# A change to a kernel

A Trainium2 kernel in Tile for eight cores. Each change is traced through the code before it is run; then its result is given, and at the end why.

## The reference

~~~python
import numpy as np
import jax
import jax.numpy as jnp
def _softmax(x, axis=-1):
    return jax.nn.softmax(x, axis=axis)
def _gelu(x):
    return jax.nn.gelu(x, approximate=True)
def _silu(x):
    return jax.nn.silu(x)
def _sigmoid(x):
    return jax.nn.sigmoid(x)
def _layernorm(x, axis=-1, eps=1e-05):
    m = jnp.mean(x, axis=axis, keepdims=True)
    v = jnp.var(x, axis=axis, keepdims=True)
    return (x - m) / jnp.sqrt(v + eps)
def _scatter_add(tgt, idx, src, axis=0):
    return tgt.at[idx].add(src)
def _segment_sum(src, seg, n):
    return jax.ops.segment_sum(src, seg, n)
kernel_name = 'mk_prb_d1_jaxref_r4_dbcecd'
def setup_float32(seed: int=0):
    np.random.seed(seed)
    _w = jnp.asarray
    def _L0_attn_setup():
        import jax, jax.numpy as jnp
        import numpy as np
        B, L, D_IN, D_OUT, H, WIN = (1, 512, 256, 256, 16, 64)
        D_H = D_OUT // H
        key = jax.random.key(0)
        ks = jax.random.split(key, 5)
        s = 0.02
        return {'x': jax.random.normal(ks[0], (B, L, D_IN), dtype=jnp.float32), 'Wq': jax.random.normal(ks[1], (D_IN, D_OUT), dtype=jnp.float32) * s, 'Wk': jax.random.normal(ks[2], (D_IN, D_OUT), dtype=jnp.float32) * s, 'Wv': jax.random.normal(ks[3], (D_IN, D_OUT), dtype=jnp.float32) * s, 'Wo': jax.random.normal(ks[4], (D_OUT, D_IN), dtype=jnp.float32) * s}
    _L0_attn_in = _L0_attn_setup()
    def _L0_ffn_setup():
        import jax, jax.numpy as jnp
        import numpy as np
        EPS = 1e-06
        LN_EPS = 1e-05
        def _absmean_core(W):
            gamma = jnp.mean(jnp.abs(W)) + EPS
            Ws = W / gamma
            Wq = jnp.sign(Ws) * jnp.minimum(jnp.round(jnp.abs(Ws)), 1.0)
            return (Wq, gamma)
        @jax.custom_vjp
        def absmean(W):
            return _absmean_core(W)[0]
        def _absmean_fwd(W):
            Wq, gamma = _absmean_core(W)
            return (Wq, gamma)
        def _absmean_bwd(gamma, g):
            return (g / gamma,)
        absmean.defvjp(_absmean_fwd, _absmean_bwd)
        def layernorm(x, w, b, eps=LN_EPS):
            mu = jnp.mean(x, axis=-1, keepdims=True)
            var = jnp.mean((x - mu) ** 2, axis=-1, keepdims=True)
            return (x - mu) * jax.lax.rsqrt(var + eps) * w + b
        key = jax.random.key(0)
        k1, k2, k3 = jax.random.split(key, 3)
        d, h = (256, 1024)
        B, T = (8, 512)
        return {'x': jax.random.normal(k1, (B, T, d), jnp.float32), 'W_fc': jax.random.normal(k2, (h, d), jnp.float32), 'ln_w': jnp.ones((h,), jnp.float32), 'ln_b': jnp.zeros((h,), jnp.float32), 'W_proj': jax.random.normal(k3, (d, h), jnp.float32)}
    _L0_ffn_in = _L0_ffn_setup()
    _d = {'L0_attn_x': _L0_attn_in['x'], 'L0_attn_Wq': _L0_attn_in['Wq'], 'L0_attn_Wk': _L0_attn_in['Wk'], 'L0_attn_Wv': _L0_attn_in['Wv'], 'L0_attn_Wo': _L0_attn_in['Wo'], 'L0_ffn_W_fc': _L0_ffn_in['W_fc'], 'L0_ffn_ln_w': _L0_ffn_in['ln_w'], 'L0_ffn_ln_b': _L0_ffn_in['ln_b'], 'L0_ffn_W_proj': _L0_ffn_in['W_proj']}
    _x0 = _d['L0_attn_x']
    _d['L0_attn_x'] = jax.random.normal(jax.random.fold_in(jax.random.key(0), 1), (8, 512, 256), dtype=_x0.dtype)
    del _x0
    return _d
def reference_float32(L0_attn_x, L0_attn_Wq, L0_attn_Wk, L0_attn_Wv, L0_attn_Wo, L0_ffn_W_fc, L0_ffn_ln_w, L0_ffn_ln_b, L0_ffn_W_proj):
    def _L0_attn_ref(x, Wq, Wk, Wv, Wo):
        import jax, jax.numpy as jnp
        import numpy as np
        B, L, D_IN, D_OUT, H, WIN = (1, 512, 256, 256, 16, 64)
        D_H = D_OUT // H
        Bx, Lx, _ = x.shape
        W = min(WIN, Lx)
        scale = D_H ** (-0.5)
        def split_heads(t):
            return t.reshape(Bx, Lx, H, D_H).transpose(0, 2, 1, 3)
        q = split_heads(x @ Wq)
        k = split_heads(x @ Wk)
        v = split_heads(x @ Wv)
        offsets = jnp.arange(W) - (W - 1)
        idx = jnp.arange(Lx)[:, None] + offsets[None, :]
        invalid = idx < 0
        idx = jnp.clip(idx, 0, Lx - 1)
        k_win = jnp.take(k, idx, axis=2)
        v_win = jnp.take(v, idx, axis=2)
        scores = jnp.einsum('bhld,bhlwd->bhlw', q, k_win) * scale
        scores = jnp.where(invalid[None, None, :, :], -jnp.inf, scores)
        attn = jax.nn.softmax(scores, axis=-1)
        ctx = jnp.einsum('bhlw,bhlwd->bhld', attn, v_win)
        ctx = ctx.transpose(0, 2, 1, 3).reshape(Bx, Lx, D_OUT)
        return ctx @ Wo
    def _L0_ffn_ref(x, W_fc, ln_w, ln_b, W_proj):
        import jax, jax.numpy as jnp
        import numpy as np
        EPS = 1e-06
        LN_EPS = 1e-05
        def _absmean_core(W):
            gamma = jnp.mean(jnp.abs(W)) + EPS
            Ws = W / gamma
            Wq = jnp.sign(Ws) * jnp.minimum(jnp.round(jnp.abs(Ws)), 1.0)
            return (Wq, gamma)
        @jax.custom_vjp
        def absmean(W):
            return _absmean_core(W)[0]
        def _absmean_fwd(W):
            Wq, gamma = _absmean_core(W)
            return (Wq, gamma)
        def _absmean_bwd(gamma, g):
            return (g / gamma,)
        absmean.defvjp(_absmean_fwd, _absmean_bwd)
        def layernorm(x, w, b, eps=LN_EPS):
            mu = jnp.mean(x, axis=-1, keepdims=True)
            var = jnp.mean((x - mu) ** 2, axis=-1, keepdims=True)
            return (x - mu) * jax.lax.rsqrt(var + eps) * w + b
        h = jnp.einsum('btd,hd->bth', x, absmean(W_fc))
        h = jax.nn.gelu(h, approximate=False)
        h = layernorm(h, ln_w, ln_b)
        return jnp.einsum('bth,dh->btd', h, absmean(W_proj))
    x = L0_attn_x
    xn = _layernorm(x, axis=-1)
    x = x + _L0_attn_ref(xn, L0_attn_Wq, L0_attn_Wk, L0_attn_Wv, L0_attn_Wo) + _L0_ffn_ref(xn, L0_ffn_W_fc, L0_ffn_ln_w, L0_ffn_ln_b, L0_ffn_W_proj)
    return x
_drawn_inputs = setup_float32
def setup_float32(seed=0):
    import zlib
    import numpy as np
    out = dict(_drawn_inputs(seed))
    spreads = {'L0_ffn_ln_w': (1.0, 0.2), 'L0_ffn_ln_b': (0.0, 0.1)}
    factors = {'L0_attn_Wq': 8.0, 'L0_attn_Wk': 8.0, 'L0_attn_Wv': 8.0, 'L0_attn_Wo': 8.0}
    for name, (base, spread) in spreads.items():
        noise = np.random.default_rng([zlib.crc32(name.encode()), seed]).standard_normal(out[name].shape)
        drawn = base * np.exp(spread * noise) if base else spread * noise
        out[name] = jnp.asarray(drawn.astype(out[name].dtype))
    for name, factor in factors.items():
        out[name] = (out[name] * factor).astype(out[name].dtype)
    return out
def setup_inputs():
    return {k: jnp.asarray(v).astype(jnp.bfloat16) for k, v in setup_float32(0).items()}
def reference(**inputs):
    out = reference_float32(**{k: v.astype(jnp.float32) for k, v in inputs.items()})
    return jax.tree.map(lambda v: v.astype(jnp.bfloat16), out)
~~~

## The kernel

This version passes the check below.

~~~python
import concourse.bass as bass
import concourse.tile as tile
from concourse import mybir
from concourse.libnrt import (
    PhysicalAddress,
    get_dma_mask_from_physical,
    logical_to_physical_core_id,
)
FP32 = mybir.dt.float32
BF16 = mybir.dt.bfloat16
ALU = mybir.AluOpType
ACTF = mybir.ActivationFunctionType
ENG = mybir.EngineType
ALL8 = ("core_a", "core_b", "hbm")
CHIP = [list(range(8))]
LO, HI = 1e-33, 1e33
def input_shard_spec():
    return {
        "L0_attn_x": (ALL8, None, None),
        "L0_ffn_W_fc": (ALL8, None),
        "L0_ffn_W_proj": (None, ALL8),
        "L0_ffn_ln_w": (ALL8,),
        "L0_ffn_ln_b": (ALL8,),
    }
def _root_of(arm):
    r = arm.logical % 8
    return logical_to_physical_core_id(arm.logical - r, arm.node_id_4, trn_type="TRN2")
def kernel(tc, ins, outs):
    nc = tc.nc
    out = outs[0]
    x = ins["L0_attn_x"]
    with (
        tc.sbuf_pool(name="const", bufs=1) as cp,
        tc.sbuf_pool(name="big", bufs=1) as bp,
        tc.sbuf_pool(name="work", bufs=4) as wp,
        tc.psum_pool(name="psc", bufs=2) as psc,
        tc.psum_pool(name="pmm", bufs=2) as pmm,
        tc.psum_pool(name="ppc", bufs=2) as ppc,
        tc.manual_schedule(engines={ENG.PE, ENG.Activation, ENG.DVE, ENG.Pool, ENG.SP}),
    ):
        x_sb = bp.tile([128, 4, 256], BF16, name="x_sb")
        xv = x[0].rearrange("(t p) d -> p t d", p=128)
        wfc = bp.tile([128, 256], BF16, name="wfc")
        wpj = bp.tile([128, 2, 128], BF16, name="wpj")
        W = {n: bp.tile([128, 2, 256], BF16, name=n) for n in ("Wq", "Wk", "Wv", "Wo")}
        lw2 = cp.tile([128, 2], BF16, name="lw2")
        def load_w(e, n):
            e.dma_start(out=W[n][:], in_=ins["L0_attn_" + n][:, :].rearrange("(c p) n -> p c n", p=128))
        nc.sync.dma_start(out=x_sb[:, 0:1], in_=xv[:, 0:1])
        nc.scalar.dma_start(out=x_sb[:, 1:2], in_=xv[:, 1:2])
        nc.scalar.dma_start(out=x_sb[:, 2:4], in_=xv[:, 2:4])
        nc.sync.dma_start(out=wfc[:], in_=ins["L0_ffn_W_fc"][:, :])
        nc.sync.dma_start(out=wpj[:], in_=ins["L0_ffn_W_proj"][:, :].rearrange("(c p) h -> p c h", p=128))
        load_w(nc.sync, "Wq")
        load_w(nc.sync, "Wk")
        load_w(nc.sync, "Wv")
        nc.sync.dma_start(out=lw2[:, 0:1], in_=ins["L0_ffn_ln_w"][:].unsqueeze(1))
        nc.sync.dma_start(out=lw2[:, 1:2], in_=ins["L0_ffn_ln_b"][:].unsqueeze(1))
        load_w(nc.sync, "Wo")
        wz = cp.tile([128, 512], BF16, name="wz")
        nc.vector.memset(wz[:], 0.0)
        ones = cp.tile([128, 128], BF16, name="ones")
        nc.vector.memset(ones[:], 1.0)
        zm = cp.tile([128, 64], BF16, name="zm")
        nc.vector.memset(zm[:], -20.0)
        hm_a = cp.tile([128, 2, 4], FP32, name="hm_a")
        nc.vector.memset(hm_a[:], 0.25)
        onesf = cp.tile([128, 128], FP32, name="onesf")
        nc.vector.memset(onesf[:], 1.0)
        eps5 = cp.tile([128, 1], FP32, name="eps5")
        nc.vector.memset(eps5[:], 1e-5)
        xnT = bp.tile([128, 2, 512], BF16, name="xnT")
        kT = bp.tile([128, 2, 576], BF16, name="kT")
        nc.vector.memset(kT[:, :, 0:64], 0.0)
        vt = bp.tile([128, 4, 2, 16, 17], BF16, name="vt")
        nc.vector.memset(vt[:, :, 1, :, 16:17], 1.0)
        nc.vector.memset(vt[0:64, 0, 0], 0.0)
        MW = 520
        mine = bp.tile([128, MW], BF16, name="mine")
        nc.vector.memset(mine[:, 512:MW], 1.0 / 1024)
        inv = cp.tile([128, 1], BF16, name="inv")
        nc.vector.memset(inv[:], 1.0 / 1024)
        tot1 = bp.tile([128, 2], FP32, name="tot1")
        tot8 = bp.tile([128, 8, 2], FP32, name="tot8")
        every = bp.tile([128, 8, MW], BF16, name="every")
        recv = [bp.tile([128, 8, 256], BF16, name=f"recv{t}") for t in range(4)]
        mhalf = cp.tile([128, 4], FP32, name="mhalf")
        nc.gpsimd.memset(mhalf[:], -0.5)
        ident = cp.tile([128, 128], BF16, name="ident")
        nc.gpsimd.affine_select(out=ident[:], in_=ones[:], pattern=[[-1, 128]], compare_op=ALU.is_equal,
                                fill=0.0, base=0, channel_multiplier=1)
        hm_b = cp.tile([128, 2, 4], FP32, name="hm_b")
        nc.gpsimd.affine_select(out=hm_b[:], in_=hm_a[:], pattern=[[-64, 2], [-16, 4]], compare_op=ALU.is_ge,
                                fill=0.0, base=0, channel_multiplier=1)
        hm_c = cp.tile([128, 2, 4], FP32, name="hm_c")
        nc.gpsimd.affine_select(out=hm_c[:], in_=hm_b[:], pattern=[[64, 2], [16, 4]], compare_op=ALU.is_ge,
                                fill=0.0, base=15, channel_multiplier=-1)
        mkT = cp.tile([128, 128], BF16, name="mkT")
        for r in range(2):
            p = slice(64 * r, 64 * r + 64)
            nc.gpsimd.affine_select(out=mkT[p, 0:64], in_=zm[p, :], pattern=[[1, 64]], compare_op=ALU.is_ge,
                                    fill=-1e30, base=-1, channel_multiplier=-1)
            nc.gpsimd.affine_select(out=mkT[p, 64:128], in_=zm[p, :], pattern=[[-1, 64]], compare_op=ALU.is_ge,
                                    fill=-1e30, base=0, channel_multiplier=1)
        with tc.collective(replica_groups=CHIP, shared_outs=[tot8[:], every[:]] + [r_[:, 1:8] for r_ in recv], sems=8) as cc:
            junkp = psc.tile([128, 2, 512], FP32, name="junkp", tag="sc")
            for k in range(8):
                nc.tensor.matmul(junkp[:, k % 2], ones[:], wz[:], start=True, stop=True)
            st = wp.tile([128, 4, 6], FP32, name="st")
            mv = wp.tile([128, 4, 2], FP32, name="mv")
            rs = wp.tile([128, 4], FP32, name="rs")
            xn = bp.tile([128, 4, 256], BF16, name="xn")
            hm = cp.tile([128, 4], FP32, name="hm")
            id2 = cp.tile([128, 64], BF16, name="id2")
            asum = wp.tile([128, 2], FP32, name="asum")
            junk = wp.tile([128, 256], BF16, name="junk")
            junk2 = wp.tile([128, 256], BF16, name="junk2")
            def bn(t):
                nc.vector.bn_stats(st[:, t], x_sb[:, t])
            def ag(t):
                nc.vector.bn_aggr(mv[:, t], st[:, t])
            ve = wp.tile([128, 4], FP32, name="ve")
            def rstd(t):
                nc.vector.tensor_scalar(ve[:, t:t + 1], mv[:, t, 1:2], 1e-5, None, ALU.add)
                nc.gpsimd.tensor_tensor(rs[:, t:t + 1], ve[:, t:t + 1], mhalf[:, 0:1], ALU.pow)
            def xnorm(t):
                nc.vector.tensor_scalar(xn[:, t], x_sb[:, t], mv[:, t, 0:1], rs[:, t:t + 1], ALU.subtract, ALU.mult)
            def xtr(t, n=1):
                pxt = pmm.tile([128, n, 2, 128], BF16, name="pxt", tag="mm")
                for k in range(n):
                    for c in range(2):
                        nc.tensor.transpose(pxt[:, k, c], xn[:, t + k, c * 128:(c + 1) * 128], ident[:])
                return pxt
            def xev(t, pxt, n=1):
                nc.scalar.copy(xnT[:, :, 128 * t:128 * (t + n)].rearrange("p c (k m) -> p k c m", m=128), pxt[:])
            nc.scalar.activation(junk[:], wfc[:], ACTF.Abs, accum_out=asum[:, 0:1])
            nc.scalar.activation(junk2[:], wpj[:].rearrange("p c h -> p (c h)"), ACTF.Abs, accum_out=asum[:, 1:2])
            nc.vector.tensor_tensor(hm[:], hm_c[:, 0], hm_c[:, 1], ALU.add)
            nc.vector.tensor_tensor(id2[:], ident[:, 0:64], ident[:, 64:128], ALU.add)
            bn(0)
            ag(0)
            rstd(0)
            bn(1)
            ag(1)
            rstd(1)
            xnorm(0)
            bn(2)
            xnorm(1)
            ag(2)
            rstd(2)
            bn(3)
            ag(3)
            rstd(3)
            xnorm(2)
            qm = bp.tile([128, 2, 8, 4, 64], BF16, name="qm")
            qT = bp.tile([128, 2, 512], BF16, name="qT")
            def proj_mm(w, hf, pool, tag):
                pq = pool.tile([128, 2, 256], FP32, name="p" + w, tag=tag)
                for g in range(2):
                    for c in range(2):
                        nc.tensor.matmul(pq[:, g], W[w][:, c, g * 128:(g + 1) * 128],
                                         xnT[:, c, 256 * hf:256 * hf + 256], start=c == 0, stop=c == 1)
                return pq
            def q_evac(pq, hf):
                nc.scalar.copy(qT[:, :, 256 * hf:256 * hf + 256], pq[:])
            def k_evac(pq, hf):
                nc.scalar.copy(kT[:, :, 64 + 256 * hf:320 + 256 * hf], pq[:])
            def q_mask(t, heads=(0, 1, 2, 3)):
                for i in heads:
                    nc.vector.tensor_scalar(qm[:, :, 2 * t:2 * t + 2, i, :],
                                            qT[:, :, 128 * t:128 * t + 128].rearrange("p g (b q) -> p g b q", q=64),
                                            hm[:, i:i + 1], None, ALU.mult)
            def v_mm(hf, pool, tag):
                pv = pool.tile([128, 2, 256], FP32, name="pv", tag=tag)
                for u in range(2):
                    t = 2 * hf + u
                    for c in range(2):
                        nc.tensor.matmul(pv[:, u], xnT[:, c, 128 * t:128 * t + 128], W["Wv"][:, c, :], start=c == 0, stop=c == 1)
                return pv
            def v_evac(pv, hf):
                ts = slice(2 * hf, 2 * hf + 2)
                (nc.vector.tensor_copy if hf else nc.scalar.copy)(vt[:, ts, 1, :, 0:16], pv[:].rearrange("p u (h d) -> p u h d", d=16))
                n = 2 - hf
                nc.sync.dma_start(out=vt[64:128, ts, 0], in_=vt[0:64, ts, 1])
                nc.sync.dma_start(out=vt[0:64, 2 * hf + 1:2 * hf + 1 + n, 0], in_=vt[64:128, 2 * hf:2 * hf + n, 1])
            def scores(n):
                t, g = divmod(n, 2)
                ps = psc.tile([128, 2, 4, 2, 64], FP32, name="ps", tag="sc")
                rows = [slice(0, 64), slice(64, 128)]
                for r in range(2):
                    nc.tensor.matmul(ps[:, r].rearrange("p i b q -> p (i b q)"), mkT[rows[r], :],
                                     id2[rows[r], :].unsqueeze(1).to_broadcast([64, 8, 64]),
                                     start=True, stop=False, tile_position=(64 * r, 0))
                for bb in range(2):
                    b = 2 * t + bb
                    for r in range(2):
                        nc.tensor.matmul(ps[:, r, :, bb, :], kT[rows[r], g, 64 * b:64 * b + 128], qm[rows[r], g, b],
                                         start=False, stop=bb == 1, tile_position=(64 * r, 0))
                return ps
            def expo(ps):
                pr = wp.tile([128, 8, 128], BF16, name="pr")
                nc.scalar.activation(pr[:].rearrange("p h q -> p (h q)"), ps[:].rearrange("p r i b q -> p (r i b q)"), ACTF.Exp)
                return pr
            pcs_ = {}
            def pvmm(n, pr):
                t, g = divmod(n, 2)
                if t > 0:
                    pc = ppc.tile([128, 8, 2, 17], FP32, name="pcw", tag="pc")
                    pcs_[t, g] = pc
                    for h in range(8):
                        nc.tensor.matmul(pc[:, h], pr[:, h], vt[:, t, :, g * 8 + h, :], start=True, stop=True)
                    return
                if g == 0:
                    pcs_[t] = ppc.tile([128, 2, 8, 17], FP32, name="pc", tag="pc")
                pc = pcs_[t]
                for h in range(8):
                    for bb in range(2):
                        nc.tensor.matmul(pc[64 * bb:64 * bb + 64, g, h, :], pr[:, h, 64 * bb:64 * bb + 64],
                                         vt[:, t, bb, g * 8 + h, :], start=True, stop=True, tile_position=(0, 64 * bb))
            cxs = {}
            cT = bp.tile([128, 4, 2, 128], BF16, name="cT")
            base = bp.tile([128, 4, 256], FP32, name="base")
            base2 = bp.tile([128, 4, 256], FP32, name="base2")
            xb = bp.tile([128, 2, 256], FP32, name="xb")
            rd = bp.tile([128, 4, 2, 8], FP32, name="rd")
            def norm_rd(t):
                nc.vector.reciprocal(rd[:, t], pcs_[t][:, :, :, 16])
            def norm_cx(t):
                cx = wp.tile([128, 2, 8, 16], BF16, name="cx")
                nc.vector.tensor_tensor(cx[:], pcs_[t][:, :, :, 0:16], rd[:, t].unsqueeze(3).to_broadcast([128, 2, 8, 16]), ALU.mult)
                cxs[t] = cx
            def norm(t):
                norm_rd(t)
                norm_cx(t)
            def rd_wide(t, g):
                nc.vector.reciprocal(rd[:, t, g], pcs_[t, g][:, :, 0, 16])
            def cx_wide(t, g):
                if g == 0:
                    cxs[t] = wp.tile([128, 2, 2, 8, 16], BF16, name="cxw")
                nc.vector.tensor_tensor(cxs[t][:, g].rearrange("p b h d -> p h b d"), pcs_[t, g][:, :, :, 0:16],
                                        rd[:, t, g].unsqueeze(2).unsqueeze(3).to_broadcast([128, 8, 2, 16]), ALU.mult)
            def ctr_wide(t, then=lambda: None):
                pt = pmm.tile([128, 2, 2, 64], FP32, name="ptw", tag="mm")
                for g in range(2):
                    for b in range(2):
                        nc.tensor.matmul(pt[:, g, b], cxs[t][:, g, b].rearrange("p h d -> p (h d)"),
                                         ident[:, 64 * b:64 * b + 64], start=True, stop=True)
                then()
                nc.vector.tensor_copy(cT[:, t].rearrange("p g (b q) -> p g b q", q=64), pt[:])
            def ctr(t):
                pt = pmm.tile([128, 2, 128], BF16, name="pt", tag="mm")
                for g in range(2):
                    nc.tensor.transpose(pt[:, g], cxs[t][:, g].rearrange("p h d -> p (h d)"), ident[:])
                nc.vector.tensor_copy(cT[:, t], pt[:])
            def wo(t):
                po = pmm.tile([128, 256], FP32, name="po", tag="mm")
                for c in range(2):
                    nc.tensor.matmul(po[:], cT[:, t, c], W["Wo"][:, c, :], start=c == 0, stop=c == 1)
                if t < 2:
                    nc.vector.tensor_tensor(base[:, t], po[:], x_sb[:, t], ALU.add)
                else:
                    nc.vector.tensor_tensor(base2[:, t], po[:], xb[:, t - 2], ALU.add)
            th = wp.tile([128, 2], FP32, name="th")
            nth = wp.tile([128, 2], FP32, name="nth")
            tern = {}
            ws = (wfc[:], wpj[:].rearrange("p c h -> p (c h)"))
            def thresholds(fill):
                nc.vector.tensor_reduce(th[:], tot8[:].rearrange("p r f -> p f r"), mybir.AxisListType.X, ALU.add)
                fill()
                nc.vector.tensor_scalar(nth[:], th[:], -0.5 / 262144.0, -0.5e-6, ALU.mult, ALU.add)
                nc.vector.tensor_scalar(th[:], th[:], 0.5 / 262144.0, 0.5e-6, ALU.mult, ALU.add)
            def ternary(i, fill):
                tb = wp.tile([128, 256], BF16, name="tb")
                nc.vector.tensor_scalar(tb[:], ws[i], nth[:, i:i + 1], None, ALU.is_lt)
                fill()
                tern[i] = bp.tile([128, 256], BF16, name=f"tern{i}")
                nc.vector.scalar_tensor_tensor(tern[i][:], ws[i], th[:, i:i + 1], tb[:], ALU.is_gt, ALU.subtract)
            def ternary_tr(i):
                pw = pmm.tile([128, 2, 128], BF16, name="pw", tag="mm")
                for c in range(2):
                    nc.tensor.transpose(pw[:, c], tern[i][:, c * 128:(c + 1) * 128], ident[:])
                return pw
            tpT = bp.tile([128, 2, 128], BF16, name="tpT")
            pr = {}
            def proj_t(w, t, pool, tag):
                pq = pool.tile([128, 2, 128], FP32, name="pt" + w, tag=tag)
                for g in range(2):
                    for c in range(2):
                        nc.tensor.matmul(pq[:, g], W[w][:, c, g * 128:(g + 1) * 128],
                                         xnT[:, c, 128 * t:128 * t + 128], start=c == 0, stop=c == 1)
                return pq
            px0 = xtr(0)
            px1 = xtr(1)
            xev(0, px0)
            xev(1, px1)
            pq0 = [proj_t("Wq", 0, ppc, "pc")]
            pk0 = [proj_t("Wk", 0, ppc, "pc")]
            ptot = pmm.tile([128, 2], FP32, name="ptot", tag="mm")
            nc.tensor.matmul(ptot[:], onesf[:], asum[:], start=True, stop=True)
            nc.vector.tensor_copy(tot1[:], ptot[:])
            inc = cc.remote_dma_broadcast_einops(tot8[:], tot1[:], remote_sem=cc.sems[0], repeat="R p f -> S p R f")
            cc.wait_inc(cc.sems[0], inc, acquire=[tot8[:]])
            pq0.append(proj_t("Wq", 1, psc, "sc"))
            pk0.append(proj_t("Wk", 1, psc, "sc"))
            pv0 = v_mm(0, pmm, "mm")
            px2 = xtr(2)
            q0 = [bp.tile([128, 2, 128], BF16, name=f"q0{u}") for u in range(2)]
            def q0_evac(u):
                nc.scalar.copy(q0[u][:], pq0[u][:])
            def k0_evac(u):
                nc.scalar.copy(kT[:, :, 64 + 128 * u:192 + 128 * u], pk0[u][:])
            def q0_mask(u, heads=(0, 1, 2, 3)):
                for i in heads:
                    nc.vector.tensor_scalar(qm[:, :, 2 * u:2 * u + 2, i, :], q0[u][:].rearrange("p g (b q) -> p g b q", q=64),
                                            hm[:, i:i + 1], None, ALU.mult)
            for u in range(2):
                q0_evac(u)
                k0_evac(u)
            q0_mask(0)
            xnorm(3)
            xev(2, px2)
            v_evac(pv0, 0)
            def unit(n):
                pr[n] = expo(scores(n))
            unit(0)
            unit(1)
            px3 = xtr(3)
            thresholds(lambda: q0_mask(1, (0,)))
            q0_mask(1, (1,))
            ternary(1, lambda: nc.vector.tensor_copy(xnT[:, :, 384:512], px3[:, 0]))
            q0_mask(1, (2, 3))
            pv1 = pmm.tile([128, 2, 256], FP32, name="pv", tag="mm")
            pq1 = ppc.tile([128, 2, 256], FP32, name="pq", tag="pc")
            pk1 = ppc.tile([128, 2, 256], FP32, name="pk", tag="pc")
            for u in range(2):
                m = slice(256 + 128 * u, 384 + 128 * u)
                for c in range(2):
                    nc.tensor.matmul(pv1[:, u], xnT[:, c, m], W["Wv"][:, c, :], start=c == 0, stop=c == 1)
                for w, p in (("Wq", pq1), ("Wk", pk1)):
                    for g in range(2):
                        for c in range(2):
                            nc.tensor.matmul(p[:, g, 128 * u:128 * u + 128], W[w][:, c, g * 128:(g + 1) * 128],
                                             xnT[:, c, m], start=c == 0, stop=c == 1)
            q_evac(pq1, 1)
            k_evac(pk1, 1)
            pw1 = ternary_tr(1)
            v_evac(pv1, 1)
            ternary(0, lambda: nc.vector.tensor_copy(tpT[:], pw1[:]))
            unit(2)
            unit(3)
            pbp = pmm.tile([128, 2, 2], FP32, name="pbp", tag="mm")
            for c in range(2):
                nc.tensor.matmul(pbp[:, :, c], tpT[:, c], lw2[:], start=True, stop=True)
            pw0 = ternary_tr(0)
            nc.vector.tensor_scalar(mine[:, 256:512], tpT[:].rearrange("p a b -> p (a b)"), lw2[:, 0:1], None, ALU.mult)
            q_mask(2, (0, 1, 2))
            nc.vector.tensor_copy(mine[:, 513:517], pbp[:].rearrange("p a c -> p (a c)"))
            nc.vector.tensor_copy(mine[:, 0:256], pw0[:].rearrange("p a b -> p (a b)"))
            nc.vector.tensor_tensor(mine[:, 517:519], pbp[:, 0], mine[:, 513:515], ALU.subtract)
            inc = cc.remote_dma_broadcast_einops(every[:], mine[:], remote_sem=cc.sems[1], repeat="R p f -> S p R f")
            cc.wait_inc(cc.sems[1], inc, acquire=[every[:]])
            q_mask(2, (3,))
            pvmm(0, pr[0])
            pvmm(1, pr[1])
            norm(0)
            q_mask(3)
            unit(4)
            unit(5)
            pvmm(2, pr[2])
            pvmm(3, pr[3])
            ctr(0)
            rd_wide(1, 0)
            rd_wide(1, 1)
            cx_wide(1, 0)
            cx_wide(1, 1)
            unit(6)
            wo(0)
            unit(7)
            pvmm(4, pr[4])
            pvmm(5, pr[5])
            flag = wp.tile([1, 1], mybir.dt.int32, name="flag")
            rdf = rd[:].rearrange("p t g h -> p (t g h)")
            def guard_clamp():
                cl = wp.tile([128, 64], FP32, name="cl")
                nc.vector.tensor_scalar(cl[:], rdf, LO, HI, ALU.max, ALU.min)
                return cl
            def guard_count(cl):
                eq = wp.tile([128, 64], FP32, name="eq")
                cnt = wp.tile([128, 1], FP32, name="cnt")
                nc.vector.scalar_tensor_tensor(eq[:], cl[:], 1.0, rdf, ALU.mult, ALU.is_equal, accum_out=cnt[:])
                return cnt
            def guard_flag(cnt):
                pf = ppc.tile([1, 1], FP32, name="pf", tag="pc")
                nc.tensor.matmul(pf[:], cnt[:], onesf[:, 0:1], start=True, stop=True)
                nc.vector.tensor_copy(flag[:], pf[:])
            def guard_value():
                return nc.values_load(flag[:], engines=[ENG.PE, ENG.DVE, ENG.Pool], min_val=0, max_val=8192,
                                      skip_runtime_bounds_check_because="only compared with 8192, never an address")
            def exact():
                ebase = wp.tile([128, 1], FP32, name="ebase")
                fm = wp.tile([128, 4], FP32, name="fm")
                se = wp.tile([128, 8, 128], FP32, name="se")
                mx = wp.tile([128, 8], FP32, name="mx")
                ee = wp.tile([128, 8, 128], BF16, name="ee")
                pre = wp.tile([128, 8, 128], BF16, name="pre")
                cx = wp.tile([128, 2, 8, 16], BF16, name="cxe")
                qs = wp.tile([128, 2, 2, 4, 64], BF16, name="qs")
                ks = wp.tile([128, 2, 192], BF16, name="ks")
                vs = wp.tile([128, 2, 16, 17], BF16, name="vs")
                ct = wp.tile([128, 2, 128], BF16, name="ct")
                rows = [slice(0, 64), slice(64, 128)]
                fa = ppc.tile([128, 512], FP32, name="fa", tag="pc")
                pc = ppc.tile([128, 2, 8, 17], FP32, name="pce", tag="pc")
                sc4 = fa[:].rearrange("p (i k) -> p i k", k=128)
                tp8 = fa[:].bitcast(BF16).rearrange("p (h k) -> p h k", k=128)
                flat = "p h k -> p (h k)"
                sem = tc.alloc_semaphore("exact")
                over = tc.alloc_semaphore("exact_over")
                tiles = [ebase, fm, se, mx, ee, pre, cx, fa, pc, qs, ks, vs, ct, rd, base, base2, qm, kT, vt, id2, mkT, ident, W["Wo"], x_sb, bc]
                steps = [0]
                per_t = 34
                it = [None]
                def run(e, f, *a):
                    if steps[0] or it[0] is not None:
                        e.wait_ge(sem, steps[0] if it[0] is None else it[0] * per_t + steps[0])
                    f(*a).then_inc(sem, 1)
                    steps[0] += 1
                def vec(f, *a):
                    run(nc.vector, f, *a)
                def pe_scores(g, r):
                    for bb in range(2):
                        q = slice(64 * bb, 64 * bb + 64)
                        pos = (64 * r, 64 * bb)
                        nc.tensor.matmul(sc4[q], id2[rows[r], :], mkT[rows[r], :].unsqueeze(1).to_broadcast([64, 4, 128]),
                                         start=True, stop=False, tile_position=pos)
                        for i in range(4):
                            i_ = nc.tensor.matmul(sc4[q, i], qs[rows[r], g, bb, i],
                                                  ks[rows[r], g, 64 * bb:64 * bb + 128], start=False, stop=i == 3,
                                                  tile_position=pos)
                    return i_
                def pe_tr(srcs):
                    for h, s in enumerate(srcs):
                        i_ = nc.tensor.transpose(tp8[:, h], s, ident[:])
                    return i_
                def pe_pv(g):
                    for h in range(8):
                        for bb in range(2):
                            q = slice(64 * bb, 64 * bb + 64)
                            i_ = nc.tensor.matmul(pc[q, g, h, :], pre[:, h, q], vs[:, bb, g * 8 + h, :],
                                                  start=True, stop=True, tile_position=(0, 64 * bb))
                    return i_
                def pe_wo():
                    for c in range(2):
                        i_ = nc.tensor.matmul(fa[:, 0:256], ct[:, c], W["Wo"][:, c, :], start=c == 0, stop=c == 1)
                    return i_
                with tc.tile_critical(name="exact", done={(over, 1): tiles}):
                    run(nc.gpsimd, nc.gpsimd.memset, ebase[:], 2.718281828459045)
                    vec(nc.vector.memset, fm[:], 0.0)
                    vec(nc.vector.memset, fm[0:64, 0:1], -1e30)
                    with nc.Fori(0, 4, engines=[ENG.PE, ENG.DVE, ENG.Pool]) as t:
                        it[0] = t
                        first = steps[0]
                        one = bass.ds(t, 1)
                        vec(nc.vector.tensor_copy, qs[:], qm[:, :, bass.ds(2 * t, 2)])
                        vec(nc.vector.tensor_copy, ks[:], kT[:, :, bass.ds(128 * t, 192)])
                        vec(nc.vector.tensor_copy, vs[:], vt[:, one].squeeze(1))
                        for g in range(2):
                            for r in range(2):
                                run(nc.tensor, pe_scores, g, r)
                                vec(nc.vector.tensor_copy, se[:, 4 * r:4 * r + 4], sc4)
                            vec(nc.vector.tensor_scalar, se[:, :, 0:64], se[:, :, 0:64], fm[:, bass.ds(t, 1)], None, ALU.add)
                            vec(nc.vector.tensor_reduce, mx[:], se[:], mybir.AxisListType.X, ALU.max)
                            vec(nc.vector.tensor_tensor, se[:], se[:], mx[:].unsqueeze(2).to_broadcast([128, 8, 128]), ALU.subtract)
                            vec(nc.vector.tensor_scalar, se[:], se[:], -87.0, None, ALU.max)
                            run(nc.gpsimd, nc.gpsimd.tensor_tensor, ee[:].rearrange(flat), ebase[:].to_broadcast([128, 1024]),
                                se[:].rearrange(flat), ALU.pow)
                            run(nc.tensor, pe_tr, [ee[:, h] for h in range(8)])
                            vec(nc.vector.tensor_copy, pre[:], tp8)
                            run(nc.tensor, pe_pv, g)
                        rdt = rd[:, bass.ds(t, 1)].squeeze(1)
                        vec(nc.vector.reciprocal, rdt, pc[:, :, :, 16])
                        vec(nc.vector.tensor_tensor, cx[:], pc[:, :, :, 0:16], rdt.unsqueeze(3).to_broadcast([128, 2, 8, 16]), ALU.mult)
                        run(nc.tensor, pe_tr, [cx[:, k].rearrange("p h d -> p (h d)") for k in range(2)])
                        vec(nc.vector.tensor_copy, ct[:], tp8[:, 0:2])
                        run(nc.tensor, pe_wo)
                        vec(nc.vector.tensor_tensor, base[:, one].squeeze(1), fa[:, 0:256], x_sb[:, one].squeeze(1), ALU.add)
                        run(nc.gpsimd, nc.gpsimd.tensor_tensor, base2[:, one].squeeze(1), base[:, one].squeeze(1), bc[:, 0], ALU.add)
                        assert steps[0] - first == per_t, steps[0] - first
                    nc.gpsimd.wait_ge(sem, first + 4 * per_t)
                    nc.gpsimd.memset(ebase[:], 0.0).then_inc(over, 1)
            def ffn1(t):
                ph = psc.tile([128, 8, 128], FP32, name="ph", tag="sc")
                for j in range(8):
                    for c in range(2):
                        nc.tensor.matmul(ph[:, j], every[:, j, c * 128:(c + 1) * 128], xnT[:, c, 128 * t:128 * t + 128],
                                         start=c == 0, stop=c == 1)
                return ph
            def ffn1_half(t, k, pool, tag):
                ph = pool.tile([128, 4, 128], FP32, name="phh", tag=tag)
                for j in range(4):
                    for c in range(2):
                        nc.tensor.matmul(ph[:, j], every[:, 4 * k + j, c * 128:(c + 1) * 128],
                                         xnT[:, c, 128 * t:128 * t + 128], start=c == 0, stop=c == 1)
                return ph
            def gelu(ph):
                gT = wp.tile([128, 8, 128], BF16, name="gT")
                nc.scalar.activation(gT[:].rearrange("p j n -> p (j n)"), ph[:].rearrange("p j n -> p (j n)"), ACTF.Gelu)
                return gT
            def sq(gT):
                g2 = wp.tile([128, 8, 128], BF16, name="g2")
                nc.vector.tensor_tensor(g2[:], gT[:], gT[:], ALU.mult)
                return g2
            def addbias(t):
                if t < 2:
                    nc.gpsimd.tensor_tensor(base2[:, t], base[:, t], bc[:, 0], ALU.add)
                else:
                    nc.gpsimd.tensor_tensor(xb[:, t - 2], x_sb[:, t], bc[:, 0], ALU.add)
            def main_mu(gT, pool, tag, between):
                pg = pool.tile([128, 258], FP32, name="pg", tag=tag)
                for j in range(8):
                    if j == 4:
                        between()
                    nc.tensor.matmul(pg[:, 0:257], gT[:, j], every[:, j, 256:513], start=j == 0, stop=j == 7)
                return pg
            def second(pg, g2):
                for j in range(8):
                    nc.tensor.matmul(pg[:, 257:258], g2[:, j], inv[:], start=j == 0, stop=j == 7)
                return pg[:, 0:256], pg[:, 256:257], pg[:, 257:258]
            def moments(gT, g2):
                pm = ppc.tile([128, 2], FP32, name="pm", tag="pc")
                for k, g_ in enumerate((gT, g2)):
                    for j in range(8):
                        nc.tensor.matmul(pm[:, k:k + 1], g_[:, j], inv[:], start=j == 0, stop=j == 7)
                return pm[:, 0:1], pm[:, 1:2]
            def main2_half(gT, k, pool, tag):
                pg = pool.tile([128, 128], FP32, name="pgh", tag=tag)
                for j in range(8):
                    nc.tensor.matmul(pg[:], gT[:, j], every[:, j, 256 + 128 * k:384 + 128 * k], start=j == 0, stop=j == 7)
                return pg[:]
            def main2(gT, pool=pmm, tag="mm"):
                pg = pool.tile([128, 256], FP32, name="pgm", tag=tag)
                for j in range(8):
                    nc.tensor.matmul(pg[:], gT[:, j], every[:, j, 256:512], start=j == 0, stop=j == 7)
                return pg[:]
            def var(mu, e2):
                m2 = wp.tile([128, 1], FP32, name="m2")
                nc.vector.scalar_tensor_tensor(m2[:], mu, mu, eps5[:], ALU.mult, ALU.subtract)
                va = wp.tile([128, 1], FP32, name="va")
                nc.vector.tensor_scalar(va[:], e2, m2[:], 1e-5, ALU.subtract, ALU.max)
                return va
            def rsq(va):
                rr = wp.tile([128, 1], FP32, name="rr")
                nc.gpsimd.tensor_tensor(rr[:], va[:], mhalf[:, 0:1], ALU.pow)
                return rr
            def stats(mu, e2):
                return rsq(var(mu, e2))
            def center(pg, mu):
                tm = wp.tile([128, 256], FP32, name="tm")
                nc.vector.scalar_tensor_tensor(tm[:], bc[:, 1], mu, pg, ALU.mult, ALU.add)
                return tm
            def fin(t, tm, rr):
                nc.vector.scalar_tensor_tensor(recv[t][:, 0], tm[:], rr[:], base2[:, t], ALU.mult, ALU.add)
            def exchange(tiles, parts, groups, sems):
                for arm in tc.SwitchCoreId([ENG.Pool, ENG.SP], n=256):
                    r = arm.logical % 8
                    root = _root_of(arm)
                    if r:
                        pa_ = PhysicalAddress.from_phys(root, node_id=arm.node_id_4)
                        mask = get_dma_mask_from_physical(int(arm) % 128, root)
                        mine_ = next(i for i, (lo, hi) in enumerate(groups) if lo <= r < hi)
                        for t in tiles:
                            for k in range(parts):
                                h = slice(256 // parts * k, 256 // parts * (k + 1))
                                cc.remote_dma(recv[t][:, r, h], recv[t][:, 0, h], remote_sem=cc.sems[sems[t][mine_]], pid=pa_.pnc,
                                              routing_id=pa_.rid, dma_engine_mask=mask)
                    else:
                        for t in tiles:
                            for i, (lo, hi) in enumerate(groups):
                                tot = 0
                                for k in range(max(lo, 1), hi):
                                    ph_ = logical_to_physical_core_id(arm.logical + k, arm.node_id_4, trn_type="TRN2")
                                    tot += parts * bin(get_dma_mask_from_physical(ph_, root)).count("1")
                                cc.wait_inc(cc.sems[sems[t][i]], tot, acquire=[recv[t][:, max(lo, 1):hi]])
                                nc.sync.dma_start(out=out[lo:hi, t * 128:(t + 1) * 128, :].rearrange("r p d -> p r d"),
                                                  in_=recv[t][:, lo:hi])
            def sq_act(gT):
                g2 = wp.tile([128, 8, 128], BF16, name="g2")
                nc.scalar.activation(g2[:], gT[:], ACTF.Square)
                return g2
            def sq_both(gT):
                g2 = wp.tile([128, 8, 128], BF16, name="g2")
                nc.scalar.activation(g2[:, 0:3], gT[:, 0:3], ACTF.Square)
                nc.vector.tensor_tensor(g2[:, 3:8], gT[:, 3:8], gT[:, 3:8], ALU.mult)
                return g2
            bsum = wp.tile([128, 6], FP32, name="bsum")
            csc = wp.tile([128, 2], FP32, name="csc")
            b16 = wp.tile([128, 6], BF16, name="b16")
            bc = bp.tile([128, 2, 256], FP32, name="bc")
            gT = {}
            g2 = {}
            pg = {}
            mu = {}
            e2 = {}
            rr = {}
            tm = {}
            rd_wide(2, 0)
            nc.vector.tensor_reduce(bsum[:], every[:, :, 513:519].rearrange("p r f -> p f r"), mybir.AxisListType.X, ALU.add)
            rd_wide(2, 1)
            nc.vector.tensor_copy(b16[:, 0:2], bsum[:, 2:4])
            nc.vector.scalar_tensor_tensor(csc[:], bsum[:, 0:2], -1.0, bsum[:, 4:6], ALU.mult, ALU.subtract)
            cx_wide(2, 0)
            nc.vector.tensor_copy(b16[:, 2:4], csc[:])
            cx_wide(2, 1)
            nc.vector.tensor_tensor(b16[:, 4:6], csc[:], b16[:, 2:4], ALU.subtract)
            ctr_wide(1)
            ph = ffn1(0)
            gT[0] = gelu(ph)
            pb = pmm.tile([128, 2, 256], FP32, name="pb", tag="mm")
            for c in range(2):
                nc.tensor.matmul(pb[:, 0, c * 128:(c + 1) * 128], b16[:, c:c + 1].to_broadcast([128, 128]), ident[:],
                                 start=True, stop=True)
            for c in range(2):
                for k in range(2):
                    nc.tensor.matmul(pb[:, 1, c * 128:(c + 1) * 128], b16[:, 2 + 2 * k + c:3 + 2 * k + c].to_broadcast([128, 128]),
                                     ident[:], start=k == 0, stop=k == 1)
            nc.vector.tensor_copy(bc[:], pb[:])
            addbias(2)
            addbias(3)
            addbias(0)
            pvmm(6, pr[6])
            pvmm(7, pr[7])
            rd_wide(3, 0)
            rd_wide(3, 1)
            cl = guard_clamp()
            cx_wide(3, 0)
            cnt = guard_count(cl)
            cx_wide(3, 1)
            wo(1)
            addbias(1)
            g2[0] = sq_act(gT[0])
            ph = ffn1(1)
            gT[1] = gelu(ph)
            ctr_wide(2, lambda: guard_flag(cnt))
            pg0 = main_mu(gT[0], psc, "sc", lambda: ctr_wide(3))
            good = guard_value()
            g2[1] = sq_act(gT[1])
            pg[0], mu[0], e2[0] = second(pg0, g2[0])
            va0 = var(mu[0], e2[0])
            wo(2)
            wo(3)
            with tc.If(good != 8192, preferred_fallthrough_block=False):
                exact()
            rr[0] = rsq(va0)
            tm[0] = center(pg[0], mu[0])
            fin(0, tm[0], rr[0])
            ph = ffn1(2)
            gT[2] = gelu(ph)
            mu[1], e2[1] = moments(gT[1], g2[1])
            rr[1] = stats(mu[1], e2[1])
            pg[1] = main2(gT[1])
            pha = ffn1_half(3, 0, psc, "sc")
            phb = ffn1_half(3, 1, pmm, "mm")
            gT[3] = wp.tile([128, 8, 128], BF16, name="gT")
            g2[3] = wp.tile([128, 8, 128], BF16, name="g2")
            g2[2] = sq_act(gT[2])
            for k, p in enumerate((pha, phb)):
                nc.scalar.activation(gT[3][:, 4 * k:4 * k + 4], p[:], ACTF.Gelu)
            tm[1] = center(pg[1], mu[1])
            fin(1, tm[1], rr[1])
            exchange((0, 1), 1, ((0, 8),), {0: (2,), 1: (3,)})
            mu[2], e2[2] = moments(gT[2], g2[2])
            pg2 = [main2_half(gT[2], k, pmm, "mm") for k in range(2)]
            rr[2] = stats(mu[2], e2[2])
            nc.scalar.activation(g2[3][:, 4:8], gT[3][:, 4:8], ACTF.Square)
            nc.vector.tensor_tensor(g2[3][:, 0:4], gT[3][:, 0:4], gT[3][:, 0:4], ALU.mult)
            mu[3], e2[3] = moments(gT[3], g2[3])
            pga = main2_half(gT[3], 0, psc, "sc")
            pgb = main2_half(gT[3], 1, pmm, "mm")
            tm[2] = wp.tile([128, 256], FP32, name="tm")
            for k in range(2):
                h = slice(128 * k, 128 * k + 128)
                nc.vector.scalar_tensor_tensor(tm[2][:, h], bc[:, 1, h], mu[2], pg2[k], ALU.mult, ALU.add)
            for k in range(2):
                h = slice(128 * k, 128 * k + 128)
                nc.vector.scalar_tensor_tensor(recv[2][:, 0, h], tm[2][:, h], rr[2][:], base2[:, 2, h], ALU.mult, ALU.add)
            m23 = wp.tile([128, 1], FP32, name="m2")
            nc.vector.scalar_tensor_tensor(m23[:], mu[3], mu[3], eps5[:], ALU.mult, ALU.subtract)
            va3 = wp.tile([128, 1], FP32, name="va")
            nc.vector.tensor_scalar(va3[:], e2[3], m23[:], 1e-5, ALU.subtract, ALU.max)
            sd3 = wp.tile([128, 1], FP32, name="sd3")
            nc.scalar.activation(sd3[:], va3[:], ACTF.Sqrt)
            rr[3] = wp.tile([128, 1], FP32, name="rr")
            tm[3] = wp.tile([128, 256], FP32, name="tm")
            nc.vector.scalar_tensor_tensor(tm[3][:, 0:128], bc[:, 1, 0:128], mu[3], pga, ALU.mult, ALU.add)
            nc.vector.reciprocal(rr[3][:], sd3[:])
            nc.vector.scalar_tensor_tensor(tm[3][:, 128:256], bc[:, 1, 128:256], mu[3], pgb, ALU.mult, ALU.add)
            for k in range(2):
                h = slice(128 * k, 128 * k + 128)
                nc.vector.scalar_tensor_tensor(recv[3][:, 0, h], tm[3][:, h], rr[3][:], base2[:, 3, h], ALU.mult, ALU.add)
            exchange((2, 3), 2, ((0, 4), (4, 8)), {2: (4, 5), 3: (6, 7)})
~~~

## The check

Each version is built for the chip and then run in the instruction-level simulator with its race detector on. The run must end, and the outputs must be finite and agree with the reference within bounds. A version can fail by a data race, a semaphore race, a deadlock, NaN or inf, wrong values, a read of memory that it has not written, or a refusal by the build. The simulator fills memory that was never written with NaN and refuses most reads of bytes that still belong to an earlier tile. Tile gives a tile its slot at its first write; tiles of one tag take their slots in the order in which the code first writes them, while other ready work may be reordered; a deadlock over slots is found when the kernel is built. The race detector takes semaphore waits and drains, with what follows from them, as order. Queue order serves between TensorE's matmuls and transposes, except in the row-tile case below; on another engine it does not order a compute instruction's write after an earlier compute instruction's read, whatever the distance. It also counts as data races, when nothing orders them, two engines on one PSUM bank and 32-partition quadrant, reads included; two matmuls from different row tiles of one tiling mode into one bank and quadrant; and two Pool instructions in which different Q7 cores both read or both write the same 16 partitions, the cores being counted from each operand's start partition. A wait on an engine's compute instruction covers its earlier compute instructions. Most reads of SBUF or PSUM bytes last written under another tensor's name are refused, padding included.

## Change 1, to the kernel above

~~~diff
--- before.py
+++ after.py
@@ -75,6 +75,7 @@
         vt = bp.tile([128, 4, 2, 16, 17], BF16, name="vt")
         nc.vector.memset(vt[:, :, 1, :, 16:17], 1.0)
         nc.vector.memset(vt[0:64, 0, 0], 0.0)
+        nc.vector.memset(vt[0:64, 0, 0, :, 16:17], 1.0)
         MW = 520
         mine = bp.tile([128, MW], BF16, name="mine")
         nc.vector.memset(mine[:, 512:MW], 1.0 / 1024)
@@ -165,9 +166,9 @@
                 nc.scalar.copy(qT[:, :, 256 * hf:256 * hf + 256], pq[:])
             def k_evac(pq, hf):
                 nc.scalar.copy(kT[:, :, 64 + 256 * hf:320 + 256 * hf], pq[:])
-            def q_mask(t, heads=(0, 1, 2, 3)):
+            def q_mask(t, heads, e):
                 for i in heads:
-                    nc.vector.tensor_scalar(qm[:, :, 2 * t:2 * t + 2, i, :],
+                    e.tensor_scalar(qm[:, :, 2 * t:2 * t + 2, i, :],
                                             qT[:, :, 128 * t:128 * t + 128].rearrange("p g (b q) -> p g b q", q=64),
                                             hm[:, i:i + 1], None, ALU.mult)
             def v_mm(hf, pool, tag):
@@ -202,36 +203,18 @@
                 nc.scalar.activation(pr[:].rearrange("p h q -> p (h q)"), ps[:].rearrange("p r i b q -> p (r i b q)"), ACTF.Exp)
                 return pr
             pcs_ = {}
-            def pvmm(n, pr):
+            def pvmm(n, pr, pool=ppc, tag="pc"):
                 t, g = divmod(n, 2)
-                if t > 0:
-                    pc = ppc.tile([128, 8, 2, 17], FP32, name="pcw", tag="pc")
-                    pcs_[t, g] = pc
-                    for h in range(8):
-                        nc.tensor.matmul(pc[:, h], pr[:, h], vt[:, t, :, g * 8 + h, :], start=True, stop=True)
-                    return
-                if g == 0:
-                    pcs_[t] = ppc.tile([128, 2, 8, 17], FP32, name="pc", tag="pc")
-                pc = pcs_[t]
+                pc = pool.tile([128, 8, 2, 17], FP32, name="pcw", tag=tag)
+                pcs_[t, g] = pc
                 for h in range(8):
-                    for bb in range(2):
-                        nc.tensor.matmul(pc[64 * bb:64 * bb + 64, g, h, :], pr[:, h, 64 * bb:64 * bb + 64],
-                                         vt[:, t, bb, g * 8 + h, :], start=True, stop=True, tile_position=(0, 64 * bb))
+                    nc.tensor.matmul(pc[:, h], pr[:, h], vt[:, t, :, g * 8 + h, :], start=True, stop=True)
             cxs = {}
             cT = bp.tile([128, 4, 2, 128], BF16, name="cT")
             base = bp.tile([128, 4, 256], FP32, name="base")
             base2 = bp.tile([128, 4, 256], FP32, name="base2")
             xb = bp.tile([128, 2, 256], FP32, name="xb")
             rd = bp.tile([128, 4, 2, 8], FP32, name="rd")
-            def norm_rd(t):
-                nc.vector.reciprocal(rd[:, t], pcs_[t][:, :, :, 16])
-            def norm_cx(t):
-                cx = wp.tile([128, 2, 8, 16], BF16, name="cx")
-                nc.vector.tensor_tensor(cx[:], pcs_[t][:, :, :, 0:16], rd[:, t].unsqueeze(3).to_broadcast([128, 2, 8, 16]), ALU.mult)
-                cxs[t] = cx
-            def norm(t):
-                norm_rd(t)
-                norm_cx(t)
             def rd_wide(t, g):
                 nc.vector.reciprocal(rd[:, t, g], pcs_[t, g][:, :, 0, 16])
             def cx_wide(t, g):
@@ -247,11 +230,6 @@
                                          ident[:, 64 * b:64 * b + 64], start=True, stop=True)
                 then()
                 nc.vector.tensor_copy(cT[:, t].rearrange("p g (b q) -> p g b q", q=64), pt[:])
-            def ctr(t):
-                pt = pmm.tile([128, 2, 128], BF16, name="pt", tag="mm")
-                for g in range(2):
-                    nc.tensor.transpose(pt[:, g], cxs[t][:, g].rearrange("p h d -> p (h d)"), ident[:])
-                nc.vector.tensor_copy(cT[:, t], pt[:])
             def wo(t):
                 po = pmm.tile([128, 256], FP32, name="po", tag="mm")
                 for c in range(2):
@@ -322,8 +300,9 @@
             v_evac(pv0, 0)
             def unit(n):
                 pr[n] = expo(scores(n))
-            unit(0)
-            unit(1)
+            for n in range(2):
+                unit(n)
+                nc.gpsimd.memset(pr[n][0:64, :, 0:64], 0.0)
             px3 = xtr(3)
             thresholds(lambda: q0_mask(1, (0,)))
             q0_mask(1, (1,))
@@ -343,6 +322,7 @@
                                              xnT[:, c, m], start=c == 0, stop=c == 1)
             q_evac(pq1, 1)
             k_evac(pk1, 1)
+            q_mask(2, (3,), nc.gpsimd)
             pw1 = ternary_tr(1)
             v_evac(pv1, 1)
             ternary(0, lambda: nc.vector.tensor_copy(tpT[:], pw1[:]))
@@ -353,22 +333,25 @@
                 nc.tensor.matmul(pbp[:, :, c], tpT[:, c], lw2[:], start=True, stop=True)
             pw0 = ternary_tr(0)
             nc.vector.tensor_scalar(mine[:, 256:512], tpT[:].rearrange("p a b -> p (a b)"), lw2[:, 0:1], None, ALU.mult)
-            q_mask(2, (0, 1, 2))
+            q_mask(2, (0, 1, 2), nc.vector)
             nc.vector.tensor_copy(mine[:, 513:517], pbp[:].rearrange("p a c -> p (a c)"))
             nc.vector.tensor_copy(mine[:, 0:256], pw0[:].rearrange("p a b -> p (a b)"))
             nc.vector.tensor_tensor(mine[:, 517:519], pbp[:, 0], mine[:, 513:515], ALU.subtract)
             inc = cc.remote_dma_broadcast_einops(every[:], mine[:], remote_sem=cc.sems[1], repeat="R p f -> S p R f")
             cc.wait_inc(cc.sems[1], inc, acquire=[every[:]])
-            q_mask(2, (3,))
+            q_mask(3, (3,), nc.gpsimd)
             pvmm(0, pr[0])
             pvmm(1, pr[1])
-            norm(0)
-            q_mask(3)
+            for g in range(2):
+                rd_wide(0, g)
+            for g in range(2):
+                cx_wide(0, g)
+            q_mask(3, (0, 1, 2), nc.vector)
             unit(4)
+            pvmm(2, pr[2], pmm, "mm")
             unit(5)
-            pvmm(2, pr[2])
             pvmm(3, pr[3])
-            ctr(0)
+            ctr_wide(0)
             rd_wide(1, 0)
             rd_wide(1, 1)
             cx_wide(1, 0)
~~~

### Trace

1. The diff, hunk by hunk.
 - `vt` setup: one more DVE memset, writing 1.0 to `vt[0:64, 0, 0, :, 16:17]`.
 - `q_mask`: `heads` loses its default, and an engine argument `e` is added.
 - `pvmm`: the t = 0 special form (tile positions, `[128, 2, 8, 17]`) goes; every t uses `[128, 8, 2, 17]`; pool and tag become parameters.
 - `norm_rd`, `norm_cx`, `norm` and `ctr` are removed, and with them the wp tag "cx" and the PSUM tile "pt".
 - After units 0 and 1, a Pool memset of `pr[n][0:64, :, 0:64]` to 0.
 - Head 3 of `q_mask(2)` and `q_mask(3)` goes to Pool, at new places; heads 0 to 2 stay on DVE.
 - `pvmm(2)` moves before `unit(5)` and takes a `pmm` slot, tag "mm"; t = 0 uses `rd_wide`, `cx_wide` and `ctr_wide`.

2. Values of the wide form at t = 0. `pc[:, h]` is `pr[:, h].T` times `vt[:, 0, :, g*8+h, :]`, 34 columns for each of 128 queries. Query block bb is right only in column group bb. `rd_wide` takes the denominator from `pcs_[t, g][:, :, 0, 16]`, group 0, for both query blocks. Queries 64-127 need the ones column of group 0 to be 1 on all 128 key rows. Rows 64-127 come from the DMA `vt[64:128, ts, 0] <- vt[0:64, ts, 1]`, which carries column 16 from the memset of 1.0. Rows 0-63 were 0 and are now 1 through the new line. The sum for the second query block is therefore complete.

3. Does the first query block then count keys that do not exist? Its window has keys -64..-1 on rows 0-63, where `kT[:, :, 0:64]` is 0, so exp gives e^-20 or 0, comparable with real terms of exp(s-20). This would spoil the denominator. `pr` flattens `(r i b q)`, so the last axis is b*64+q, and columns 0:64 are block 0. The Pool memset zeroes exactly rows 0:64 by those columns, for n = 0 and 1, which are t = 0 with g = 0 and 1. The nonexistent keys add 0, and `vt[0:64, 0, 0, :, 0:16]` stays 0. The values hold.

4. The unused halves. For queries 0-63 in group 1, `pc` holds a finite mix of real V rows. `cx_wide` multiplies by a finite `rd`. `ctr_wide` contracts over queries with `ident[:, 64*b:64*b+64]`, which is 0 on the other block's queries, so finite garbage times 0 vanishes. `cT[:, 0]` viewed `p g (b q)` gives query order 0..127, as `wo(0)` reads it. All bytes of `cxs[0]` are written, by g = 0 and g = 1, before `ctr_wide(0)`.

5. Order around `pr[n]`. ACT writes the whole tile, Pool overwrites a part, PE reads in `pvmm(0)` and `pvmm(1)`. All three go through the one tile named in `pr[n]`, so the dependencies ACT to Pool and Pool to PE are recorded and get semaphores. The slot is reused by `unit(4)`, whose exp must wait for the release of `pr[0]`, after the memset and the matmuls. No unordered pair remains.

6. Pool partition clause. The memset starts at partition 0 and covers 64 partitions, cores 0-3 on 0-63. The Pool `tensor_scalar` calls start at 0 on 128 partitions in qm, qT and hm. Older Pool operations that start at 64 touch only `mkT` and `zm`. The kernel above already has a full-width Pool `tensor_tensor` in `rstd` after these, and it passes, so that pairing is not new; the new calls all start at 0, so among them no 16 partitions fall to different Q7 cores.

7. Legality of the Pool operands. `qm`, `qT`, `hm` and `pr` are all SBUF, and the Trainium skill's PSUM page forbids Pool only PSUM operands. The pattern is `[128, 2, 2, 64]` with an fp32 `[128, 1]` scalar and bf16 data; start partitions are 0. Nothing printed speaks against `tensor_scalar` on Pool. The skill does not list that form by name for Pool, so a small doubt remains.

8. `qm` written by two engines. For t = 2, Pool writes index i = 3 and DVE i = 0, 1, 2: separate 64-element runs. `scores(4)` and `scores(5)` read all four i and so depend on both engines. Pool's input `qT[:, :, 256:384]` is written by `q_evac(pq1, 1)`, called two lines earlier. For t = 3 the Pool call also precedes `unit(6)`. Every `q_mask` call now passes three arguments. No missing write.

9. The two DVE memsets of `vt` overlap: 0.0 over `vt[0:64, 0, 0]`, then 1.0 over column 16. Is this write after write ordered? Both target one tile, and Tile tracks write-after-write overlap, so the second is ordered after the first. No later DMA writes `vt[0:64, 0, 0]`: for hf = 0 the second DMA writes t = 1 and 2, and for hf = 1 t = 3.

10. Slots of "pc" (2). Order: pq1, pk1, (0,0), (0,1), (1,1), (2,0), (2,1). (0,0) and (0,1) wait for `q_evac` and `k_evac` on ACT. (1,1), from `pvmm(3)`, waits for `cx_wide(0, 0)`; on DVE that stands behind the two `rd_wide(0, g)` and needs only `pvmm(0)` and `pvmm(1)`, which PE has passed. (2,0) waits for `cx_wide(0, 1)`, and (2,1) for `cx_wide(1, 1)`, which needs `pvmm(3)`, earlier on PE. No cycle.

11. Slots of "mm" (2). Order: pbp, pw0, (1,0), ptw of t = 0, po of t = 0, ptw of t = 1. (1,0) needs the copy of pw0 into `mine`, ahead of `rd_wide(0, 0)` on DVE. ptw 0 needs pbp's last reader, `mine[:, 517:519]`, also ahead of it. po 0 needs the `cT[:, 0]` copy, which needs only `ctr_wide(0)`'s matmuls, earlier on PE. ptw 1 needs `cx_wide(1, 0)`; DVE reaches it after that same copy. The single insertion leaves the later neighbours as they were. The tile is 8*2*17*4 = 1088 bytes, within one 2 KiB bank.

12. Slots of "pr" (4) and the Pool queue. exp of units 4 to 7 needs `pvmm(0)` to `pvmm(3)`; on PE each stands before the scores that need the exp's release, so none waits on itself. Pool's sequence is: first broadcast, two memsets, `q_mask(2)`, second broadcast, `q_mask(3)`. If the `wait_inc` for tot8 or every sits on Pool, it waits for other cores' sends, which need `tot1` and `mine`; neither depends on a later Pool instruction of any core. No hang closes.

13. The side path. `exact()` copies `vt[:, one]` into `vs`, so its ones column on rows 0-63 at t = 0 is now 1. `fm[0:64, 0:1]` is -1e30 for those keys, clamped to -87, and e^-87 beside a denominator of at least 1 is nothing. `rd[:, 0]` is fully written by the two `rd_wide(0, g)` calls before `guard_clamp`, so the count stays 64 per partition, 8192 in all.

14. Removed names: `norm`, `norm_rd`, `norm_cx` and `ctr` have no calls left, and `pcs_[t]` with a single key has no reader left. SBUF shrinks by tag "cx"; "cxw" now has four tiles in four slots.

15. Weighing. Nothing found leads to a failure. The riskiest access is the Pool overwrite of `pr[0:64, :, 0:64]` between exp and `pvmm`, closed by the tile dependencies of step 5, paired with the new ones column that would be wrong without it. The remaining doubt is the Pool `tensor_scalar` form. The forecast is a pass.

Verdict before the run: it passes the check (chance of passing: 88 in 100).

### Result

The version passed the check.

## Why change 1 passed

A near version gave wrong values:

~~~text
AssertionError: relative error 5.227147e+10 > 2e-2
assert 52271472731.20512 < 0.02
~~~

From that version to this one:

~~~diff
--- before.py
+++ after.py
@@ -76,4 +76,5 @@
         nc.vector.memset(vt[:, :, 1, :, 16:17], 1.0)
         nc.vector.memset(vt[0:64, 0, 0], 0.0)
+        nc.vector.memset(vt[0:64, 0, 0, :, 16:17], 1.0)
         MW = 520
         mine = bp.tile([128, MW], BF16, name="mine")
@@ -300,6 +301,7 @@
             def unit(n):
                 pr[n] = expo(scores(n))
-            unit(0)
-            unit(1)
+            for n in range(2):
+                unit(n)
+                nc.gpsimd.memset(pr[n][0:64, :, 0:64], 0.0)
             px3 = xtr(3)
             thresholds(lambda: q0_mask(1, (0,)))
~~~

The weak place is the single denominator: `rd_wide` takes `pcs_[t, g][:, :, 0, 16]`, group 0, for both query blocks of t = 0. Rows 0-63 of `vt` group 0 there stand for keys before the sequence and are cleared by `nc.vector.memset(vt[0:64, 0, 0], 0.0)`. For queries 64-127 those same rows of `pr` are keys 0-63, so column 16 must be 1 on them. `nc.vector.memset(vt[0:64, 0, 0, :, 16:17], 1.0)` supplies that. It would also count the nonexistent keys for queries 0-63, so `nc.gpsimd.memset(pr[n][0:64, :, 0:64], 0.0)` clears exactly those weights for units 0 and 1.

The near version lacks both lines. Queries 0-63 are right there, but the denominators of queries 64-127 omit keys 0-63; query 64 divides by its own weight alone. Score differences then appear as exponential factors, which likely gives the finite 5.227147e+10; the message names no element. One line without the other was not run.

The earlier kernel was protected at t = 0 by taking group bb for query block bb, through `vt[:, t, bb, g * 8 + h, :]`, placed by the output slice `pc[64 * bb:64 * bb + 64, g, h, :]`, and `rd[:, t]` over that compact tile. The deciding rule, that one denominator must sum every valid key and no other, comes from the code and the reference.

On a chip. No chip run of this version is shown, and a pass in the simulator leaves that open.

The trace in hindsight. The forecast was right. Steps 2 and 3 decided it: the ones column completes queries 64-127, and the Pool memset keeps queries 0-63 clean. Recounted: 8*2*17*4 = 1088 bytes, 64*128 = 8192, and the two-slot orders of "pc" and "mm" as listed. Step 7 left open whether Pool takes `tensor_scalar` in this form; the build accepted it. Step 12 rested on a condition about where `wait_inc` runs; by default it executes nothing and holds no engine, so its conclusion stands.

To carry over. When a blockwise softmax is widened so that one ones column serves several query blocks, check for each block which key rows that column must count, and that rows standing for absent keys have zero weight.
